# A change to a kernel

A Trainium2 kernel in raw Bass. Each change is traced through the code before it is run; then its result is given, and at the end why.

## The inputs

From the reference program:

~~~python
kernel_name = 'mk_conv_seq_d2_conv_nchw128_r2_345388'
~~~

The reference program's inputs, by name, type and shape:

~~~text
x: float32 [8, 64, 64, 64]
L0_conv_gn_g: float32 [64]
L0_conv_gn_b: float32 [64]
L0_conv_ciw: float32 [64, 64]
L0_conv_cib: float32 [64]
L0_conv_pe: float32 [1000, 64]
L0_conv_ln1g: float32 [64]
L0_conv_ln1b: float32 [64]
L0_conv_wq: float32 [64, 64]
L0_conv_bq: float32 [64]
L0_conv_wk: float32 [64, 64]
L0_conv_bk: float32 [64]
L0_conv_wv: float32 [64, 64]
L0_conv_bv: float32 [64]
L0_conv_win: float32 [192, 64]
L0_conv_bin_: float32 [192]
L0_conv_wout: float32 [64, 64]
L0_conv_bout: float32 [64]
L0_conv_ln2g: float32 [64]
L0_conv_ln2b: float32 [64]
L0_conv_w1: float32 [128, 64]
L0_conv_b1: float32 [128]
L0_conv_w2: float32 [128, 64]
L0_conv_b2: float32 [128]
L0_conv_w3: float32 [64, 128]
L0_conv_b3: float32 [64]
L0_conv_cow: float32 [64, 64]
L0_conv_cob: float32 [64]
L1_conv_w1: float32 [64, 64, 3, 3]
L1_conv_b1: float32 [64]
L1_conv_w2: float32 [64, 64, 3, 3]
L1_conv_b2: float32 [64]
~~~

## The kernel

This version passes the check below. Parts that the changes do not touch are left out, as marked.

~~~python
import concourse.bass as bass
from concourse import mybir
from contextlib import ExitStack
B, C, HW = 8, 64, 64
HEADS = 8
HD = C // HEADS
HID = 2 * C
PIX = HW * HW
TILE = 2 * HW
TILES = PIX // TILE
PAIRS = B // 2
P = 2 * C
SLOTS = HW // 2 + 1
PADW = HW + 2
STEPS = 3
H_STEP = 1.0 / 3.0
TAPS = 3
PRODS = 4
DUO = HW // 2
# ... lines 20 to 23 left out
def wait(eng, sem, n):
    if isinstance(n, int) and n <= 0:
        return
    eng.wait_ge(sem, n)
def setup_weights(nc, d, top):
    with ExitStack() as ctx:
        def sb(name, shape, dt=F32):
            return ctx.enter_context(nc.sbuf_tensor(name, shape, dt))
        def ps(name, shape):
            return ctx.enter_context(nc.psum_tensor(name, shape, F32))
        def sem(name):
            return ctx.enter_context(nc.semaphore(name))
# ... lines 36 to 49 left out
        cw2 = sb("cw2", [C, TAPS * TAPS, 2, C])
# ... lines 51 to 58 left out
        convf = sb("convf", [P, 2, TAPS, P])
        convu = sb("convu", [P, 2, PRODS, P])
        outer = sb("outer", [P, 2, P])
        xst = top["xs"][:, :, :, :].rearrange("p b s w -> p (b s w)")
# ... lines 63 to 75 left out
        core_loaded, rest_loaded, pe_done, dve_done = sem("core_loaded"), sem("rest_loaded"), sem("pe_done"), sem("dve_done")
        taps_loaded, cw2_done, taps_mm, convf_zero = sem("taps_loaded"), sem("cw2_done"), sem("taps_mm"), sem("convf_zero")
        convf_out, outer_done, sides_done, scaled = sem("convf_out"), sem("outer_done"), sem("sides_done"), sem("scaled")
        whi_done, wlo_done, wcat_act = sem("whi_done"), sem("wlo_done"), sem("wcat_act")
        xin = [sem(f"xin{p}") for p in range(PAIRS)]
        rs_ready, beta_moved = sem("rs_ready"), sem("beta_moved")
# ... lines 82 to 89 left out
        core = [
            (win[:, :, :], d["L0_conv_win"].rearrange("(t o) i -> o t i", t=3)),
            (top["consts"][:, :], d["consts"][:, 0:K_GRP]), (group[:, :], d["consts"][:, K_GRP:K_END]),
            (wout2[:, :, :], twice("L0_conv_wout")), (cow2[:, :, :], twice("L0_conv_cow")),
            (pen[:, :], d["L0_conv_pe"][0:B, :]),
            (wqkv[:, 0, :], d["L0_conv_wq"]), (wqkv[:, 1, :], d["L0_conv_wk"]), (wqkv[:, 2, :], d["L0_conv_wv"]),
# ... lines 96 to 101 left out
        rest = [(top["cols"][C * k:C * k + C, 0:1], column("L0_conv_ln2g")) for k in range(2)]
# ... lines 103 to 106 left out
        rest += [(top["cols"][:, col:col + 1], column(name)) for col, name in ((2, "L0_conv_b1"), (3, "L0_conv_b2"))]
        rest += [(top["cols"][C * k:C * k + C, col:col + 1], column(name)) for k in range(2) for col, name in
                 ((1, "L0_conv_bout"), (4, "L0_conv_cob"), (6, "L1_conv_b1"), (7, "L1_conv_b2"))]
        taps = [(cw[k][:, :, :], d[f"L1_conv_w{k + 1}"].rearrange("o i a b -> o i (a b)")) for k in range(2)]
        all_core, all_rest = 16 * len(core), 16 * len(rest)
        at = {}
        block = ctx.enter_context(nc.Block())
        def x_pair(p):
            return d["x"][2 * p:2 * p + 2].rearrange("b c h w -> (b c) (h w)")
        blocks = [(ky, a, b, slot) for ky in range(TAPS) for a in range(2) for b in range(2) for slot in range(2)
# ... lines 117 to 123 stand in the diff
                    .then_inc(cw2_done, 1)
            act.wait_ge(taps_mm, k + 1)
            act.wait_ge(convf_zero, k + 1)
            for ky, a, b, slot in blocks:
                ra, rb = slice(C * a, C * a + C), slice(C * b, C * b + C)
                act.activation(convf[ra, slot, :, rb], pt[3 + ky][ra, 0:TAPS * C].rearrange("p (t o) -> p t o", t=TAPS),
# ... lines 130 to 153 stand in the diff
            n = [0]
            def link(ins, name=None):
                n[0] += 1
                ins.then_inc(dve_done, 1)
                dve.wait_ge(dve_done, n[0])
                if name:
                    at[name] = n[0]
            def gn_chunks():
# ... lines 162 to 173 left out
            def low_weights(i):
                dve.wait_ge(wcat_act, i + 1)
                link(dve.scalar_tensor_tensor(top["wcat_lo"][0:C, i, :], wall[:, :], ga[:, i:i + 1],
                                              top["wcat_hi"][0:C, i, :].bitcast(F32), ALU.mult, ALU.subtract))
            link(dve.memset(ones1[:, :], 1.0))
            link(dve.memset(gexp[:, :], -0.5))
            link(dve.memset(top["half"][:, :], -0.5))
# ... lines 181 to 186 left out
            for k, col in enumerate((LN1B, BQ, BK, BV)):
# ... lines 188 to 191 left out
            for k in range(2):
                half = slice(C * k, C * k + C)
                link(dve.tensor_copy(top["woutT"][half, half], pt[1][half, 0:C]))
# ... lines 195 to 206 left out
            for k in range(2):
                cols = slice(C * (k + 1), C * (k + 2))
                link(dve.tensor_copy(basis[:, cols].rearrange("p (e h) -> p e h", h=HEADS),
# ... lines 210 to 218 left out
            link(dve.tensor_scalar(top["w1T"][:, :], w1raw[:, :], top["cols"][:, 0:1], None, ALU.mult))
# ... lines 220 to 222 left out
            link(dve.tensor_tensor(top["cols"][:, 4:5], pt[2][:, 0:1], top["cols"][:, 4:5], ALU.add))
            link(dve.tensor_tensor(top["cols"][:, 2:3], pt[2][:, 8:9], top["cols"][:, 2:3], ALU.add))
            link(dve.tensor_scalar(top["cols"][:, 8:9], top["cols"][:, 7:8], H_STEP, None, ALU.mult), "small")
# ... lines 226 to 253 left out
        def _(sp):
            for dst, src in core[0::2]:
                sp.dma_start(dst, src).then_inc(core_loaded, 16)
            for p in range(PAIRS):
                sp.dma_start(xst[:, PIX * p:PIX * (p + 1)], x_pair(p)).then_inc(xin[p], 16)
            sp.dma_start(top["xt"][:, :, :], d["x"].rearrange("b c h w -> c b (h w)")[:, :, 0:TILE])\
                .then_inc(top["xt_in"], 16)
            sp.wait_ge(dve_done, at["beta"])
            for part, weights in enumerate((top["wcat_hi"], top["wcat_lo"])):
                sp.dma_start(weights[C:C + 1, :, :].bitcast(F32), beta[:, part, :].bitcast(F32)).then_inc(beta_moved, 16)
            sp.wait_ge(beta_moved, 32)
        @block.scalar
        def _(act):
            for dst, src in core[1::2]:
                act.dma_start(dst, src).then_inc(core_loaded, 16)
            act.wait_ge(taps_loaded, 16 * len(taps))
            for k in range(2):
                conv_weights_act(act, k)
            act.wait_ge(dve_done, at["ga"])
            for i in range(B):
                act.activation(top["wcat_hi"][0:C, i, :], wall[:, :], ACT.Identity, scale=ga[:, i:i + 1])\
                    .then_inc(wcat_act, 1)
        @block.gpsimd
        def _(pool):
            for dst, src in taps:
                pool.dma_start(dst, src).then_inc(taps_loaded, 16)
            for dst, src in rest:
                pool.dma_start(dst, src).then_inc(rest_loaded, 16)
            for k in range(2):
                conv_weights_pool(pool, k)
            pool.wait_ge(dve_done, at["gvar"])
            pool.tensor_tensor(ga[:, :], gvar[:, :], gexp[:, :], ALU.pow).then_inc(rs_ready, 1)
        @block.tensor
        def _(pe):
            def need(name):
# ... lines 289 to 340 left out
def attention_block(nc, d, top):
    with ExitStack() as ctx:
        def sb(name, shape, dt=F32):
            return ctx.enter_context(nc.sbuf_tensor(name, shape, dt))
        def ps(name, shape):
            return ctx.enter_context(nc.psum_tensor(name, shape, F32))
        def sem(name):
            return ctx.enter_context(nc.semaphore(name))
        N = PAIRS * TILE
        S = B * B * HEADS
# ... lines 351 to 381 left out
        xhi_done, xlo_done, rows_zeroed = sem("xhi_done"), sem("xlo_done"), sem("rows_zeroed")
        xr_in = [sem("xr_in0"), sem("xr_in1")]
        qkv_mm, scoresT_mm, scores_mm, av_mm = sem("qkv_mm"), sem("scoresT_mm"), sem("scores_mm"), sem("av_mm")
        z1_mm, cen2_mm, g_mm, var2_mm = sem("z1_mm"), sem("cen2_mm"), sem("g_mm"), sem("var2_mm")
        rstd2_mm, a_mm, out_mm = sem("rstd2_mm"), sem("a_mm"), sem("out_mm")
        raw_out, scoresT_out, z_out, z1_out = sem("raw_out"), sem("scoresT_out"), sem("z_out"), sem("z1_out")
        sq2_out, cen2_out, exp_out, gelu_out = sem("sq2_out"), sem("cen2_out"), sem("exp_out"), sem("gelu_out")
        stats_done, tiny_done, smax_done, shift_done = sem("stats_done"), sem("tiny_done"), sem("smax_done"), sem("shift_done")
        den_done, rden_done, qkv_done, p1_dve = sem("den_done"), sem("rden_done"), sem("qkv_done"), sem("p1_dve")
        p2_dve, tn2_done, gated_done, x_done = sem("p2_dve"), sem("tn2_done"), sem("gated_done"), sem("x_done")
        var2_done = sem("var2_done")
        rstd1_done, rstd2_done, attn_done = sem("rstd1_done"), sem("rstd2_done"), sem("attn_done")
        p1_pool, p2_pool = sem("p1_pool"), sem("p2_pool")
        ident, center = top["consts"][:, K_ID:K_ID + P], top["consts"][:, K_CEN:K_CEN + P]
        cmean = top["consts"][:, K_MEAN:K_MEAN + P]
        cols = top["cols"]
# ... lines 398 to 400 left out
        xs = top["xs"]
        def upto(n):
            return min(n, TILES) if isinstance(n, int) else n
        def p1_product(eng, k, i, es=slice(0, HD)):
# ... lines 405 to 462 left out
        tkeep_out = sem("tkeep_out")
# ... lines 464 to 466 left out
        def pe_g(pe, t, k, e):
            if e == 1:
                wait(pe, shift_done, upto(t + 2))
            half = slice(C * e, C * e + C)
            pe.matmul((b6, b3)[e][:, :], top["w2T"][half, :], z1[k][half, :], start=True, stop=True).then_inc(g_mm, 1)
# ... lines 472 to 485 left out
        rrep_done = sem("rrep_done")
        def pe_a(pe, t, e):
# ... lines 488 to 492 left out
            half = slice(C * e, C * e + C)
            pe.matmul((b4, b6)[e][:, :], top["w1T"][half, :], tn2[half, :], start=True, stop=True).then_inc(a_mm, 1)
# ... lines 495 to 498 left out
        def pe_cow(pe, t, k, e):
            if isinstance(t, int):
                wait(pe, x_done, 4 * t)
            half = slice(C * e, C * e + C)
# ... lines 503 to 509 left out
        def act_xhi(act, t):
            act.wait_ge(xt_in, 16 * (t + 1))
            wait(act, qkv_mm, 4 * t)
            act.activation(top["xt_hi"][0:C, :, :], top["xt"][:, :, :], ACT.Identity).then_inc(xhi_done, 1)
        def pool_xlo(pool, t):
            pool.wait_ge(xhi_done, t + 1)
            wait(pool, xlo_done, 2 * t)
            for half in range(2):
                imgs = slice(half * B // 2, (half + 1) * B // 2)
                pool.tensor_tensor(top["xt_lo"][0:C, imgs, :], top["xt"][:, imgs, :],
                                   top["xt_hi"][0:C, imgs, :].bitcast(F32), ALU.subtract).then_inc(xlo_done, 1)
# ... lines 521 to 529 left out
        def act_scores_t(act, t):
            wait(act, scoresT_mm, t + 1)
            wait(act, scores_mm, t)
            act.activation(scoresT[:, :, :].rearrange("p a b -> p (a b)"), b2[:, :], ACT.Identity).then_inc(scoresT_out, 1)
        def act_keep(act, t, k):
            wait(act, raw_out, 4 * (t + 1))
            wait(act, z1_mm, t)
            act.activation(tkeep[:, :, :], traw[k][:, :, :], ACT.Identity).then_inc(tkeep_out, 1)
        def act_z(act, t):
            wait(act, av_mm, t + 1)
            wait(act, z1_mm, t)
            act.activation(z[:, :], b4[:, :], ACT.Identity).then_inc(z_out, 1)
        def act_z1(act, t, k):
            wait(act, z1_mm, t + 1)
            act.activation(z1[k][:, :], b6[:, :], ACT.Identity, bias=cols[:, 1:2]).then_inc(z1_out, 1)
        def act_center(act, t):
# ... lines 546 to 549 left out
            act.activation(cen2[:, :], b4[:, :], ACT.Identity).then_inc(cen2_out, 1)
        def act_exp(act, t):
# ... lines 552 to 554 left out
            act.activation(exps[:, :], shifted[:, :], ACT.Exp, scale=float(HD) ** -0.5).then_inc(exp_out, 1)
        def act_gelu(act, t, e):
            wait(act, g_mm, 2 * t + e + 1)
            wait(act, gated_done, 2 * t + e - 1)
            act.activation(gel[e][:, :], (b6, b3)[e][:, :], ACT.Gelu, bias=cols[:, 3:4]).then_inc(gelu_out, 1)
        def dve_softmax_max(dve, t):
            wait(dve, scores_mm, t + 1)
            wait(dve, rden_done, t)
            view = b3[:, :].rearrange("p (i j h) -> p i h j", i=B, j=B)
            dve.tensor_reduce(smax[:, :].rearrange("p (i h) -> p i h", i=B), view, AX.X, ALU.max).then_inc(smax_done, 1)
# ... lines 565 to 570 left out
        def dve_softmax_sum(dve, t):
            wait(dve, exp_out, t + 1)
            wait(dve, rden_done, t)
            dve.tensor_reduce(den[:, :].rearrange("p (i h) -> p i h", i=B),
                              exps[:, :].rearrange("p (i j h) -> p i h j", i=B, j=B), AX.X, ALU.add).then_inc(den_done, 1)
# ... lines 576 to 584 left out
        def dve_var1(dve, t, step):
            if step == 0:
                wait(dve, stats_done, B * (t + 1))
                wait(dve, rstd1_done, t)
                dve.tensor_tensor(tiny[:, 0, :], st1[:, :, 1], st1[:, :, 4], ALU.subtract).then_inc(tiny_done, 1)
                dve.tensor_tensor(tiny[:, 1, :], st1[:, :, 2], st1[:, :, 5], ALU.add).then_inc(tiny_done, 1)
            if step == 1:
# ... lines 592 to 594 left out
                dve.tensor_scalar(tiny[:, 1, :], tiny[:, 1, :], 1.0 / C, 1e-5, ALU.mult, ALU.add).then_inc(tiny_done, 1)
            if step == 2:
                wait(dve, tiny_done, 5 * t + 4)
                dve.tensor_tensor(tiny[:, 3, :], tiny[:, 2, :], tiny[:, 1, :], ALU.add).then_inc(tiny_done, 1)
        def dve_qkv(dve, t, k):
# ... lines 600 to 602 left out
            for i in range(B):
                dve.scalar_tensor_tensor(qkv[k][:, i, :], raw[k][:, i, :], rstd1[:, i:i + 1], top["brep"][:, :],
                                         ALU.mult, ALU.add).then_inc(qkv_done, 1)
        def dve_p1(dve, t, k, images):
# ... lines 607 to 610 left out
            p1_product(dve, k, ND, slice(0, HD // 2)).then_inc(p1_dve, 1)
# ... lines 612 to 621 left out
        def dve_var2(dve, t):
            wait(dve, var2_mm, t + 1)
            wait(dve, rstd2_done, t)
            dve.tensor_scalar(var2[:, :], b4[:, ::C], 1e-5, None, ALU.add).then_inc(var2_done, 1)
# ... lines 626 to 630 left out
        def dve_gated(dve, t, e):
# ... lines 632 to 634 left out
            dve.scalar_tensor_tensor(gated[e][:, :], (b4, b6)[e][:, :], cols[:, 2:3], gel[e][:, :], ALU.add, ALU.mult)\
                .then_inc(gated_done, 1)
        def dve_x(dve, t, k, e, rs=(0, 1)):
            if isinstance(t, int):
                dve.wait_ge(xr_in[k], 32 * ((t - k) // 2 + 1))
            else:
                dve.wait_ge(xr_in[k], (t - k) * 16 + 32)
            wait(dve, out_mm, 2 * t + e + 1)
# ... lines 643 to 649 stand in the diff
            wait(pool, tiny_done, 5 * t + 5)
            wait(pool, qkv_done, B * t)
            pool.tensor_tensor(rstd1[:, :], tiny[:, 3, :], top["half"][:, :], ALU.pow).then_inc(rstd1_done, 1)
        def pool_attn(pool, t):
            wait(pool, rden_done, t + 1)
            wait(pool, p2_dve, ND * t)
            wait(pool, p2_pool, NP * t)
            r = rden[:, :].rearrange("p (i h) -> p i h", i=B).unsqueeze(2).broadcast_to([P, B, B, HEADS])
# ... lines 658 to 664 left out
        def pool_rstd2(pool, t):
            wait(pool, var2_done, t + 1)
            wait(pool, rrep_done, t)
            pool.tensor_tensor(rstd2[:, :], var2[:, :], top["half"][:, :], ALU.pow).then_inc(rstd2_done, 1)
        def pool_p1(pool, t, k):
            wait(pool, qkv_done, B * (t + 1))
            wait(pool, scoresT_mm, t)
            for i in range(ND, B):
                p1_product(pool, k, i, slice(HD // 2 if i == ND else 0, HD)).then_inc(p1_pool, 1)
        def sp_xt(sp, t):
            wait(sp, xlo_done, 2 * t)
            src = x_flat[:, :, bass.ds(t * TILE, TILE)]
            sp.dma_start(top["xt"][:, :, :], src).then_inc(xt_in, 16)
        def sp_xr(sp, t, k):
            wait(sp, x_done, 4 * (t - 1))
            for r in range(2):
                half = slice(C * (1 - r), C * (1 - r) + C)
                sp.dma_start(xr[k][half, :, :],
                             x_rows[:, :, bass.ds(2 * t + r, 1), :].rearrange("c b r w -> c b (r w)")).then_inc(xr_in[k], 16)
        def pe_iteration(pe, t, k, new, mid, cur, old, last):
# ... lines 685 to 700 left out
            if cur:
# ... lines 702 to 705 left out
            if cur:
# ... lines 707 to 710 left out
            if cur:
# ... lines 712 to 715 left out
        def act_iteration(act, t, k, new, mid, cur, old, last):
# ... lines 717 to 736 left out
        def dve_iteration(dve, t, k, new, mid, cur, old, last):
# ... lines 738 to 741 left out
            if cur:
# ... lines 743 to 753 left out
            if last:
                dve_x(dve, t - 2, k, 0, (0,))
# ... lines 756 to 758 left out
            for step in range(3):
                if new:
                    dve_var1(dve, t + 2, step)
                if last:
                    dve_x(dve, t - 2, k, *((0, (1,)), (1, (0,)), (1, (1,)))[step])
# ... lines 764 to 768 left out
            if cur:
                dve_var2(dve, t)
        def pool_iteration(pool, t, k, new, mid, cur, old, last):
# ... lines 772 to 775 left out
            if cur:
# ... lines 777 to 783 left out
        def sp_iteration(sp, t, k, new, mid, cur, old, last):
            if not isinstance(t, int) or t + 4 < TILES:
                sp_xt(sp, t + 4)
            if cur:
                sp_xr(sp, t, k)
        def run(eng, iteration):
            def peeled(t):
                exists = [0 <= u < TILES for u in (t + 2, t + 1, t, t - 1, t - 2)]
                iteration(eng, t, t % 2, *exists)
            first, last = 4, TILES - 4
            for t in range(-2, first):
                peeled(t)
            with eng.Fori(first // 2, last // 2) as pair:
                for k in range(2):
                    iteration(eng, pair * 2 + k, k, True, True, True, True, True)
            for t in range(last, TILES + 2):
                peeled(t)
        block = ctx.enter_context(nc.Block())
        @block.tensor
        def _(pe):
            run(pe, pe_iteration)
        @block.scalar
        def _(act):
            act_xhi(act, 0)
# ... lines 808 to 815 stand in the diff
            run(pool, pool_iteration)
        @block.sync
        def _(sp):
            sp_xt(sp, 1)
            run(sp, sp_iteration)
def conv_steps(nc, d, top):
    with ExitStack() as ctx:
        def sb(name, shape, dt=F32):
            return ctx.enter_context(nc.sbuf_tensor(name, shape, dt))
# ... lines 825 to 1075 stand in the diff
                sp_image(sp, img)
            sp.wait_ge(stored, STORED * B)
def program(nc, d):
    with ExitStack() as ctx:
        def sb(name, shape, dt=F32):
# ... lines 1081 to 1089 stand in the diff
            def sbi(name, shape, dt=F32):
                return inner.enter_context(nc.sbuf_tensor(name, shape, dt))
            top.update({
                "consts": sbi("consts", [P, K_GRP]),
                "half": sbi("half", [P, B]),
                "xt": sbi("xt", [C, B, TILE]),
                "xt_hi": sbi("xt_hi", [C + 1, B, TILE], F32R), "xt_lo": sbi("xt_lo", [C + 1, B, TILE], F32R),
                "wcat_hi": sbi("wcat_hi", [C + 1, B, 4 * C], F32R), "wcat_lo": sbi("wcat_lo", [C + 1, B, 4 * C], F32R),
                "woutT": sbi("woutT", [P, P]), "cowT": sbi("cowT", [P, C]),
# ... lines 1099 to 1104 left out
_INS = ["x"] + ["L0_conv_" + n for n in (
    "gn_g gn_b ciw cib pe ln1g ln1b wq bq wk bk wv bv win bin_ wout bout ln2g ln2b w1 b1 w2 b2 w3 b3 cow cob").split()] \
    + ["L1_conv_" + n for n in "w1 b1 w2 b2".split()]
def kernel(**inputs):
# ... lines 1109 to 1114 left out
    for k in range(2):
        half = slice(C * k, C * k + C)
        consts[half, K_CEN + C * k:K_CEN + C * k + C] = np.eye(C) - 1.0 / C
        consts[half, K_MEAN + C * k:K_MEAN + C * k + C] = 1.0 / C
# ... lines 1119 to 1128 left out
    d["out"] = nc.dram_tensor("out_y", (B, C, HW, HW), mb.dt.float32, kind="ExternalOutput").ap()
# ... lines 1130 to 1132 left out
~~~

## The check

Each version is built for the chip and then run in the instruction-level simulator with its race detector on. The run must end, and the outputs must be finite and agree with the reference within bounds. A version can fail by a data race, a semaphore race, a deadlock, NaN or inf, wrong values, a read of memory that it has not written, or a refusal by the build. The simulator fills memory that was never written with NaN and refuses most reads of bytes that still belong to an earlier tile.

## Change 1, to the kernel above

~~~diff
--- before.py
+++ after.py
@@ -117,7 +117,6 @@
                   if 2 * slot + a - b == ky]
         BLOCKS = len(blocks)
         def conv_weights_act(act, k):
-            h = (1.0, H_STEP)[k]
             wait(act, taps_mm, k)
             for half in range(2):
                 act.activation(cw2[:, :, half, :], cw[k][:, :, :].rearrange("o i t -> o t i"), ACT.Identity)\
@@ -130,24 +129,32 @@
                                ACT.Identity).then_inc(convf_out, 1)
             act.wait_ge(convf_out, BLOCKS * (k + 1))
             wait(act, wlo_done, k)
-            act.activation(convu[:, :, 0, :], convf[:, :, 0, :], ACT.Identity, scale=h).then_inc(scaled, 1)
-            act.activation(convu[:, :, 1, :], convf[:, :, 2, :], ACT.Identity, scale=-h).then_inc(scaled, 1)
-            act.wait_ge(sides_done, 2 * (k + 1))
-            act.activation(convu[:, :, 2:4, :], convu[:, :, 2:4, :], ACT.Identity, scale=0.5 * h).then_inc(scaled, 1)
-            act.wait_ge(scaled, 3 * (k + 1))
-            act.activation(top["cwh"][k][:, :, :, :], convu[:, :, :, :], ACT.Identity).then_inc(whi_done, 1)
+            if k == 0:
+                act.activation(convu[:, :, 0, :], convf[:, :, 0, :], ACT.Identity).then_inc(scaled, 1)
+                act.activation(convu[:, :, 1, :], convf[:, :, 2, :], ACT.Identity, scale=-1.0).then_inc(scaled, 1)
+                act.wait_ge(sides_done, 2)
+                act.activation(convu[:, :, 2:4, :], convu[:, :, 2:4, :], ACT.Identity, scale=0.5).then_inc(scaled, 1)
+                act.wait_ge(scaled, 3)
+                act.activation(top["cwh"][0][:, :, :, :], convu[:, :, :, :], ACT.Identity).then_inc(whi_done, 1)
+            else:
+                act.activation(convu[:, :, 0:TAPS, :], convf[:, :, :, :], ACT.Identity, scale=H_STEP).then_inc(scaled, 1)
+                act.wait_ge(scaled, 4)
+                act.activation(top["cwh"][1][:, :, :, :], convu[:, :, 0:TAPS, :], ACT.Identity).then_inc(whi_done, 1)
         def conv_weights_pool(pool, k):
             wait(pool, scaled, 3 * k)
             wait(pool, sides_done, 2 * k)
+            wait(pool, outer_done, k)
             wait(pool, wlo_done, k)
             pool.memset(convf[:, :, :, :], 0.0).then_inc(convf_zero, 1)
             pool.wait_ge(convf_out, BLOCKS * (k + 1))
-            pool.tensor_tensor(outer[:, :, :], convf[:, :, 0, :], convf[:, :, 2, :], ALU.add).then_inc(outer_done, 1)
-            pool.wait_ge(outer_done, k + 1)
-            for j, op in ((2, ALU.add), (3, ALU.subtract)):
-                pool.tensor_tensor(convu[:, :, j, :], outer[:, :, :], convf[:, :, 1, :], op).then_inc(sides_done, 1)
+            if k == 0:
+                pool.tensor_tensor(outer[:, :, :], convf[:, :, 0, :], convf[:, :, 2, :], ALU.add).then_inc(outer_done, 1)
+                pool.wait_ge(outer_done, 1)
+                for j, op in ((2, ALU.add), (3, ALU.subtract)):
+                    pool.tensor_tensor(convu[:, :, j, :], outer[:, :, :], convf[:, :, 1, :], op).then_inc(sides_done, 1)
             pool.wait_ge(whi_done, k + 1)
-            pool.tensor_tensor(top["cwl"][k][:, :, :, :], convu[:, :, :, :], top["cwh"][k][:, :, :, :].bitcast(F32),
+            taps = (PRODS, TAPS)[k]
+            pool.tensor_tensor(top["cwl"][k][:, :, :, :], convu[:, :, 0:taps, :], top["cwh"][k][:, :, :, :].bitcast(F32),
                                ALU.subtract).then_inc(wlo_done, 1)
         @block.vector
         def _(dve):
@@ -643,7 +650,7 @@
             for r in rs:
                 half = slice(C * (1 - r), C * (1 - r) + C)
                 dve.scalar_tensor_tensor(
-                    xs[half, e::2, bass.ds(t + r, 1), :].rearrange("p q s w -> p q (s w)"),
+                    xs[half, e::2, bass.ds(t + r, 1), 1:1 + HW].rearrange("p q s w -> p q (s w)"),
                     out_of(e, r).rearrange("p (q w) -> p q w", q=PAIRS), cols[half, 4:5], xr[k][half, e::2, :],
                     ALU.add, ALU.add).then_inc(x_done, 1)
         def pool_rstd1(pool, t):
@@ -808,8 +815,9 @@
             run(act, act_iteration)
         @block.vector
         def _(dve):
-            dve.memset(xs[0:C, :, 0, :], 0.0).then_inc(rows_zeroed, 1)
-            dve.memset(xs[C:P, :, SLOTS - 1, :], 0.0).then_inc(rows_zeroed, 1)
+            dve.memset(xs[0:C, :, 0, 1:1 + HW], 0.0).then_inc(rows_zeroed, 1)
+            dve.memset(xs[C:P, :, SLOTS - 1, 1:1 + HW], 0.0).then_inc(rows_zeroed, 1)
+            dve.memset(xs[:, :, :, 0:PADW:PADW - 1], 0.0).then_inc(rows_zeroed, 1)
             run(dve, dve_iteration)
         @block.gpsimd
         def _(pool):
@@ -825,251 +833,214 @@
         def sem(name):
             return ctx.enter_context(nc.semaphore(name))
         QA = [(0, 7), (7, 7), (14, 7), (21, 6), (27, 6)]
-        QM = [(8 * q, 8) for q in range(4)]
-        NA, NM = len(QA), len(QM)
-        PER_STEP = NA + NM
-        PER_IMAGE = STEPS * PER_STEP
-        MOST = 8
-        RING = 3
-        tiles = [(s, c, q) for s in range(STEPS) for c in range(2) for q in range((NM, NA)[c])]
+        NA = len(QA)
+        WIDE, CHUNK = 16, 8
+        NW, NC = 2, 4
+        PER_IMAGE = STEPS * NA
+        RING, BANKS = 3, 4
         xs, cols = top["xs"], top["cols"]
         a_hi, a_lo = (sb(n, [P, SLOTS, PRODS, DUO], F32R) for n in ("a_hi", "a_lo"))
-        m_hi, m_lo = (sb(n, [P, SLOTS + 1, PRODS, DUO], F32R) for n in ("m_hi", "m_lo"))
-        m1b = [sb(f"m1b{k}", [P, MOST, DUO]) for k in range(RING)]
-        duo = [sb(f"duo{k}", [P, 2, MOST, DUO]) for k in range(RING)]
-        hidden = [sb(f"hidden{k}", [P, MOST, PADW]) for k in range(RING)]
-        mixed = [sb(f"mixed{k}", [P, MOST, PRODS, DUO]) for k in range(RING)]
-        cur = sb("cur", [P, SLOTS, PADW])
-        banks = [[ctx.enter_context(nc.psum_tensor(f"conv{k}_{h}", [P, 2, MOST, DUO], F32)) for h in range(2)]
-                 for k in range(4)]
-        zeroed, conv_mm, m1_out, sums_done, duo_done = sem("zeroed"), sem("conv_mm"), sem("m1_out"), sem("sums_done"), sem("duo_done")
-        relu_done, x_added, mix03_done, mix12_done = sem("relu_done"), sem("x_added"), sem("mix03_done"), sem("mix12_done")
-        hi03_done, hi12_done, lo03_done, lo12_done = sem("hi03_done"), sem("hi12_done"), sem("lo03_done"), sem("lo12_done")
+        h_hi, h_lo = (sb(n, [P, SLOTS + 1, PADW], F32R) for n in ("h_hi", "h_lo"))
+        m1b = [sb(f"m1b{k}", [P, WIDE, DUO]) for k in range(NW)]
+        y = [sb(f"y{k}", [P, WIDE, HW]) for k in range(NW)]
+        mixed = [sb(f"mixed{k}", [P, 7, PRODS, DUO]) for k in range(RING)]
+        wino = ctx.enter_context(nc.psum_tensor("wino", [P, PRODS, WIDE, DUO], F32))
+        flat = [ctx.enter_context(nc.psum_tensor(f"flat{k}", [P, CHUNK, HW], F32)) for k in range(BANKS)]
+        zeroed, m1_mm, m2_mm, m03_mm, flat_mm = sem("zeroed"), sem("m1_mm"), sem("m2_mm"), sem("m03_mm"), sem("flat_mm")
+        m1_out, sums_done, y_done, x_added = sem("m1_out"), sem("sums_done"), sem("y_done"), sem("x_added")
+        h_hi_done, h_lo_done, mix_done = sem("h_hi_done"), sem("h_lo_done"), sem("mix_done")
+        a_hi_done, a_lo_done = sem("a_hi_done"), sem("a_lo_done")
         result_done, stored = sem("result_done"), sem("stored")
-        fetched, staged = sem("fetched"), sem("staged")
-        ZEROED = 1 + 4 + RING
-        def slot_tile(slots, last):
-            return [q for q, (s0, cnt) in enumerate(slots) if s0 <= last < s0 + cnt][0]
-        def bank_free(n):
-            before = [k for k in range(n) if k % 4 == n % 4]
-            return before[-1] + 1 if before else [k for k in range(PER_IMAGE) if k % 4 == n % 4][-1] + 1 - PER_IMAGE
+        ZEROED = 4
+        def steps(img, s):
+            return img * STEPS + s
         def pairs(view):
             return view.rearrange("p s (j two) -> p two s j", two=2)
-        def stored_tile(img, s0, cnt):
-            return xs[:, bass.ds(img, 1), s0:s0 + cnt, :].rearrange("p b s w -> p (b s) w")
-        def fetch(act, q, x):
+        def image(img):
+            return xs[:, bass.ds(img, 1), :, :].rearrange("p b s w -> p (b s) w")
+        def mixes(last, s):
+            return not (last and s == STEPS - 1)
+        def product(pe, q, j):
+            k = 0
+            for slot in range(2):
+                for w, x in ((top["cwh"][0], a_hi), (top["cwh"][0], a_lo), (top["cwl"][0], a_hi)):
+                    m = pe.matmul(wino[:, j, :, :], w[:, slot, j, :],
+                                  x[:, WIDE * q + slot:WIDE * q + slot + WIDE, j, :], start=(k == 0), stop=(k == 5))
+                    k += 1
+            return m
+        def pe_wino(pe, img, s, q):
+            g = steps(img, s)
+            n = g * NW + q
+            pe.wait_ge(a_lo_done, g * NA + (3, 5)[q])
+            wait(pe, m1_out, n)
+            product(pe, q, 2).then_inc(m1_mm, 1)
+            wait(pe, sums_done, n * 2)
+            product(pe, q, 3).then_inc(m2_mm, 1)
+            wait(pe, y_done, n)
+            product(pe, q, 0)
+            product(pe, q, 1).then_inc(m03_mm, 1)
+        def freed(img, k):
+            if k >= BANKS:
+                return img * PER_IMAGE + k - BANKS + 1
+            return img * PER_IMAGE - PER_IMAGE + [j for j in range(PER_IMAGE) if j % BANKS == k][-1] + 1
+        def pe_flat(pe, img, s, q):
             s0, cnt = QA[q]
-            act.activation(cur[:, s0:s0 + cnt, 1:1 + HW], x, ACT.Identity).then_inc(fetched, 1)
-        def target(n):
-            s, c, q = tiles[n]
-            s0, cnt = (QM, QA)[c][q]
-            hi, lo = ((m_hi, m_lo), (a_hi, a_lo))[c]
-            s0 += 1 - c
-            return hi[:, s0:s0 + cnt, :, :], lo[:, s0:s0 + cnt, :, :], cnt
-        def mixes(last, n):
-            return not (last and n >= PER_IMAGE - NA)
-        def mix03(eng, src, cnt, v, r):
-            if not (isinstance(v, int) and v < RING):
-                eng.wait_ge(lo03_done, v - RING + 1)
-            eng.tensor_tensor(mixed[r][:, 0:cnt, 0:2, :].rearrange("p s two j -> p two s j"),
-                              pairs(src[:, :, 0:HW]), pairs(src[:, :, 2:2 + HW]), ALU.subtract).then_inc(mix03_done, 1)
-        def mix12(eng, src, cnt, v, r):
-            if not (isinstance(v, int) and v < RING):
-                eng.wait_ge(lo12_done, v - RING + 1)
-            even = src[:, :, 1:1 + HW].rearrange("p s (j two) -> p s j two", two=2)[:, :, :, 0]
-            odd = src[:, :, 1:1 + HW].rearrange("p s (j two) -> p s j two", two=2)[:, :, :, 1]
-            eng.tensor_tensor(mixed[r][:, 0:cnt, 2, :], even, odd, ALU.add).then_inc(mix12_done, 1)
-            eng.tensor_tensor(mixed[r][:, 0:cnt, 3, :], odd, even, ALU.subtract).then_inc(mix12_done, 1)
-        def act_hi03(act, exists, n, v, r):
-            if exists:
-                hi, lo, cnt = target(n)
-                act.wait_ge(mix03_done, v + 1)
-                act.activation(hi[:, :, 0:2, :], mixed[r][:, 0:cnt, 0:2, :], ACT.Identity).then_inc(hi03_done, 1)
-        def act_hi12(act, exists, n, v, r):
-            if exists:
-                hi, lo, cnt = target(n)
-                act.wait_ge(mix12_done, 2 * v + 2)
-                act.activation(hi[:, :, 2:4, :], mixed[r][:, 0:cnt, 2:4, :], ACT.Identity).then_inc(hi12_done, 1)
-        def dve_lo(dve, n, v, r):
-            hi, lo, cnt = target(n)
-            dve.wait_ge(hi03_done, v + 1)
-            dve.tensor_tensor(lo[:, :, 0:2, :], mixed[r][:, 0:cnt, 0:2, :], hi[:, :, 0:2, :].bitcast(F32),
-                              ALU.subtract).then_inc(lo03_done, 1)
-        def pool_lo(pool, n, v, r):
-            hi, lo, cnt = target(n)
-            pool.wait_ge(hi12_done, v + 1)
-            pool.tensor_tensor(lo[:, :, 2:4, :], mixed[r][:, 0:cnt, 2:4, :], hi[:, :, 2:4, :].bitcast(F32),
-                               ALU.subtract).then_inc(lo12_done, 1)
-        def pe_image(pe, img, first):
-            base = img * PER_IMAGE
-            for n, (s, c, q) in enumerate(tiles):
-                need = bank_free(n)
-                if not (first and need <= 0):
-                    pe.wait_ge(duo_done, base + need)
-                s0, cnt = (QM, QA)[c][q]
-                if c == 0:
-                    v = s * PER_STEP + slot_tile(QA, s0 + cnt)
-                else:
-                    v = s * PER_STEP + NA + slot_tile(QM, min(s0 + cnt - 1, SLOTS - 2))
-                pe.wait_ge(lo03_done, base + v + 1)
-                pe.wait_ge(lo12_done, base + v + 1)
-                hi, lo = ((a_hi, a_lo), (m_hi, m_lo))[c]
-                wh, wl = top["cwh"][c], top["cwl"][c]
-                for j in range(PRODS):
-                    k = 0
-                    for slot in range(2):
-                        for w, x in ((wh, hi), (wh, lo), (wl, hi)):
-                            m = pe.matmul(banks[n % 4][j // 2][:, j % 2, 0:cnt, :], w[:, slot, j, :],
-                                          x[:, s0 + slot:s0 + slot + cnt, j, :], start=(k == 0), stop=(k == 5))
-                            k += 1
-                m.then_inc(conv_mm, 1)
-        def act_m1(act, img, n, first):
-            s, c, q = tiles[n]
-            cnt = (QM, QA)[c][q][1]
-            act.wait_ge(conv_mm, img * PER_IMAGE + n + 1)
-            if not (first and n < RING):
-                act.wait_ge(sums_done, 2 * (img * PER_IMAGE + n - RING + 1))
-            act.activation(m1b[n % RING][:, 0:cnt, :], banks[n % 4][1][:, 0, 0:cnt, :], ACT.Identity,
-                           bias=cols[:, (6, 8)[c]:(7, 9)[c]]).then_inc(m1_out, 1)
-        def act_result(act, img, n, last):
-            s, c, q = tiles[n]
+            k = s * NA + q
+            pe.wait_ge(h_lo_done, steps(img, s) * NC + min(s0 + cnt - 1, SLOTS - 2) // CHUNK + 1)
+            wait(pe, x_added, freed(img, k))
+            i = 0
+            for w, x in ((top["cwh"][1], h_hi), (top["cwh"][1], h_lo), (top["cwl"][1], h_hi)):
+                for slot in range(2):
+                    for kx in range(TAPS):
+                        m = pe.matmul(flat[k % BANKS][:, 0:cnt, :], w[:, slot, kx, :],
+                                      x[:, s0 + slot:s0 + slot + cnt, kx:kx + HW], start=(i == 0), stop=(i == 17))
+                        i += 1
+            m.then_inc(flat_mm, 1)
+        def pe_image(pe, img):
+            for s in range(STEPS):
+                for q in range(NW):
+                    pe_wino(pe, img, s, q)
+                for q in range(NA):
+                    pe_flat(pe, img, s, q)
+        def act_m1(act, img, s, q):
+            n = steps(img, s) * NW + q
+            act.wait_ge(m1_mm, n + 1)
+            wait(act, sums_done, (n - NW + 1) * 2)
+            act.activation(m1b[q][:, :, :], wino[:, 2, :, :], ACT.Identity, bias=cols[:, 6:7]).then_inc(m1_out, 1)
+        def act_hidden(act, img, s, q):
+            act.wait_ge(y_done, steps(img, s) * NW + q + 1)
+            for c in range(2):
+                s0 = WIDE * q + CHUNK * c
+                act.activation(h_hi[:, 1 + s0:1 + s0 + CHUNK, 1:1 + HW], y[q][:, CHUNK * c:CHUNK * (c + 1), :], ACT.Relu)\
+                    .then_inc(h_hi_done, 1)
+        def act_a_hi(act, g, s, q):
             s0, cnt = QA[q]
-            act.wait_ge(x_added, img * (XA * STEPS) + XA * s + adds(q + 1))
-            act.activation(stored_tile(img, s0, cnt), cur[:, s0:s0 + cnt, 1:1 + HW], ACT.Relu).then_inc(result_done, 1)
-            if not last:
-                act.wait_ge(staged, img * NA + q + 1)
-                act.wait_ge(result_done, img * NA + q + 1)
-                fetch(act, q, hidden[n % RING][:, 0:cnt, 1:1 + HW])
-        def act_image(act, img, first, last):
-            base = img * PER_IMAGE
-            for n, (s, c, q) in enumerate(tiles):
-                s0, cnt = (QM, QA)[c][q]
-                act_m1(act, img, n, first)
-                if c == 1 and s == STEPS - 1 and not last:
-                    act.activation(hidden[n % RING][:, 0:cnt, 1:1 + HW], stored_tile(img + 1, s0, cnt), ACT.Identity)\
-                        .then_inc(staged, 1)
-                act_hi12(act, mixes(last, n - 2), n - 2, base + n - 2 + NA, (n - 2 + NA) % RING)
-                act_hi03(act, mixes(last, n - 1), n - 1, base + n - 1 + NA, (n - 1 + NA) % RING)
-                if c == 0:
-                    act.wait_ge(duo_done, base + n + 1)
-                    act.activation(pairs(hidden[n % RING][:, 0:cnt, 1:1 + HW]), duo[n % RING][:, :, 0:cnt, :], ACT.Relu)\
-                        .then_inc(relu_done, 1)
-                elif s == STEPS - 1:
-                    if q > 0:
-                        act_result(act, img, n - 1, last)
-                    if q == NA - 1:
-                        act_result(act, img, n, last)
-        XA = NA + 2
-        def adds(q):
-            return q + (q >= 1) + (q == NA)
-        def dve_image(dve, img, first, last):
-            base = img * PER_IMAGE
-            for n, (s, c, q) in enumerate(tiles):
-                s0, cnt = (QM, QA)[c][q]
-                y = duo[n % RING]
-                dve.wait_ge(m1_out, base + n + 1)
-                for half, op in ((0, ALU.add), (1, ALU.subtract)):
-                    dve.tensor_tensor(y[:, half, 0:cnt, :], m1b[n % RING][:, 0:cnt, :], banks[n % 4][1][:, 1, 0:cnt, :],
-                                      op).then_inc(sums_done, 1)
-                dve.wait_ge(sums_done, 2 * (base + n + 1))
-                dve.tensor_tensor(y[:, :, 0:cnt, :], y[:, :, 0:cnt, :], banks[n % 4][0][:, :, 0:cnt, :], ALU.add)\
-                    .then_inc(duo_done, 1)
-                if mixes(last, n - 1):
-                    dve_lo(dve, n - 1, base + n - 1 + NA, (n - 1 + NA) % RING)
-                if c == 1:
-                    dve.wait_ge(duo_done, base + n + 1)
-                    if s == 0:
-                        dve.wait_ge(fetched, img * NA + q + 1)
-                    parts = [(slice(0, P), s0, cnt)]
-                    if q == 0:
-                        parts = [(slice(C, P), 0, 1), (slice(0, P), 1, cnt - 1)]
-                    if q == NA - 1:
-                        parts = [(slice(0, P), s0, cnt - 1), (slice(0, C), SLOTS - 1, 1)]
-                    for part, p0, pc in parts:
-                        xv = pairs(cur[part, p0:p0 + pc, 1:1 + HW])
-                        dve.tensor_tensor(xv, xv, y[part, :, p0 - s0:p0 - s0 + pc, :], ALU.add).then_inc(x_added, 1)
-                if mixes(last, n):
-                    mix03(dve, source(dve, img, n), cnt, base + n + NA, (n + NA) % RING)
-        def source(eng, img, n):
-            s, c, q = tiles[n]
-            s0, cnt = (QM, QA)[c][q]
-            if c == 0:
-                eng.wait_ge(relu_done, img * (NM * STEPS) + NM * s + q + 1)
-                return hidden[n % RING][:, 0:cnt, :]
-            if s < STEPS - 1:
-                eng.wait_ge(x_added, img * (XA * STEPS) + XA * s + adds(q + 1))
-            else:
-                eng.wait_ge(staged, img * NA + q + 1)
-                return hidden[n % RING][:, 0:cnt, :]
-            return cur[:, s0:s0 + cnt, :]
-        def pool_image(pool, img, first, last):
-            base = img * PER_IMAGE
-            for n, (s, c, q) in enumerate(tiles):
-                if mixes(last, n - 2):
-                    pool_lo(pool, n - 2, base + n - 2 + NA, (n - 2 + NA) % RING)
-                if mixes(last, n):
-                    cnt = (QM, QA)[c][q][1]
-                    mix12(pool, source(pool, img, n), cnt, base + n + NA, (n + NA) % RING)
-        def first_mix(eng, mix, split, lag):
-            for q, (s0, cnt) in enumerate(QA):
-                eng.wait_ge(fetched, q + 1)
-                mix(eng, cur[:, s0:s0 + cnt, :], cnt, q, q % RING)
-                if q < NA - lag:
-                    split(eng, PER_IMAGE - NA + q, q, q % RING)
+            act.wait_ge(mix_done, g * NA + q + 1)
+            act.activation(a_hi[:, s0:s0 + cnt, :, :], mixed[(s * NA + q) % RING][:, 0:cnt, :, :], ACT.Identity).then_inc(a_hi_done, 1)
+        def act_result(act, img, q):
+            s0, cnt = QA[q]
+            act.wait_ge(x_added, img * PER_IMAGE + (STEPS - 1) * NA + q + 1)
+            view = image(img)[:, s0:s0 + cnt, 1:1 + HW]
+            act.activation(view, view, ACT.Relu).then_inc(result_done, 1)
+        def act_image(act, img, last):
+            for s in range(STEPS):
+                for q in range(NW):
+                    act_m1(act, img, s, q)
+                    act_hidden(act, img, s, q)
+                if mixes(last, s):
+                    act.wait_ge(m03_mm, (steps(img, s) + 1) * NW)
+                for q in range(NA):
+                    if mixes(last, s):
+                        act_a_hi(act, steps(img, s) + 1, s + 1, q)
+                    if s == STEPS - 1:
+                        act_result(act, img, q)
+        def dve_y(dve, img, s, q):
+            n = steps(img, s) * NW + q
+            dve.wait_ge(m1_out, n + 1)
+            dve.wait_ge(m2_mm, n + 1)
+            wait(dve, h_hi_done, (n - NW + 1) * 2)
+            even_odd = pairs(y[q][:, :, :])
+            for half, op in ((0, ALU.add), (1, ALU.subtract)):
+                dve.tensor_tensor(even_odd[:, half], m1b[q][:, :, :], wino[:, 3, :, :], op).then_inc(sums_done, 1)
+            dve.wait_ge(m03_mm, n + 1)
+            dve.wait_ge(sums_done, (n + 1) * 2)
+            dve.tensor_tensor(even_odd, even_odd, wino[:, 0:2, :, :], ALU.add).then_inc(y_done, 1)
+        def dve_h_lo(dve, img, s, q):
+            for c in range(2):
+                s0 = WIDE * q + CHUNK * c
+                dve.wait_ge(h_hi_done, steps(img, s) * NC + q * 2 + c + 1)
+                dve.scalar_tensor_tensor(h_lo[:, 1 + s0:1 + s0 + CHUNK, 1:1 + HW], y[q][:, CHUNK * c:CHUNK * (c + 1), :], 0.0,
+                                         h_hi[:, 1 + s0:1 + s0 + CHUNK, 1:1 + HW].bitcast(F32), ALU.max, ALU.subtract)\
+                    .then_inc(h_lo_done, 1)
+        def dve_x(dve, img, s, q):
+            s0, cnt = QA[q]
+            k = s * NA + q
+            dve.wait_ge(flat_mm, img * PER_IMAGE + k + 1)
+            parts = [(slice(0, P), s0, cnt)]
+            if q == 0:
+                parts = [(slice(C, P), 0, 1), (slice(0, P), 1, cnt - 1)]
+            if q == NA - 1:
+                parts = [(slice(0, C), SLOTS - 1, 1), (slice(0, P), s0, cnt - 1)]
+            for part, p0, pc in parts:
+                view = xs[part, bass.ds(img, 1), p0:p0 + pc, 1:1 + HW].rearrange("p b s w -> p (b s) w")
+                m = dve.scalar_tensor_tensor(view, flat[k % BANKS][part, p0 - s0:p0 - s0 + pc, :], cols[part, 8:9], view,
+                                             ALU.add, ALU.add)
+            m.then_inc(x_added, 1)
+        def dve_mix(dve, src, g, s, q):
+            s0, cnt = QA[q]
+            r = mixed[(s * NA + q) % RING]
+            wait(dve, a_lo_done, g * NA + q - RING + 1)
+            x = src[:, s0:s0 + cnt, :]
+            dve.tensor_tensor(r[:, 0:cnt, 0:2, :].rearrange("p s two j -> p two s j"),
+                              pairs(x[:, :, 0:HW]), pairs(x[:, :, 2:2 + HW]), ALU.subtract)
+            even_odd = pairs(x[:, :, 1:1 + HW])
+            dve.tensor_tensor(r[:, 0:cnt, 2, :], even_odd[:, 0], even_odd[:, 1], ALU.add)
+            dve.tensor_tensor(r[:, 0:cnt, 3, :], even_odd[:, 1], even_odd[:, 0], ALU.subtract).then_inc(mix_done, 1)
+        def dve_a_lo(dve, g, s, q):
+            s0, cnt = QA[q]
+            dve.wait_ge(a_hi_done, g * NA + q + 1)
+            dve.tensor_tensor(a_lo[:, s0:s0 + cnt, :, :], mixed[(s * NA + q) % RING][:, 0:cnt, :, :],
+                              a_hi[:, s0:s0 + cnt, :, :].bitcast(F32), ALU.subtract).then_inc(a_lo_done, 1)
+        def dve_image(dve, img, last):
+            for s in range(STEPS):
+                for q in range(NW):
+                    dve_y(dve, img, s, q)
+                    dve_h_lo(dve, img, s, q)
+                g = steps(img, s) + 1
+                for q in range(NA):
+                    dve_x(dve, img, s, q)
+                    if mixes(last, s):
+                        if s < STEPS - 1:
+                            dve.wait_ge(x_added, img * PER_IMAGE + s * NA + q + 1)
+                            dve_mix(dve, image(img), g, s + 1, q)
+                        else:
+                            dve_mix(dve, image(img + 1), g, s + 1, q)
+                        if q > 0:
+                            dve_a_lo(dve, g, s + 1, q - 1)
+                if mixes(last, s):
+                    dve_a_lo(dve, g, s + 1, NA - 1)
         out = d["out"].rearrange("b c (p r) w -> b r c p w", r=2)
-        STORED = 16 * 2 * NM
+        STORED = 16 * 2 * NC
         def sp_image(sp, img):
-            for q in range(NM):
-                s0 = 8 * q
-                sp.wait_ge(result_done, img * NA + slot_tile(QA, s0 + 8) + 1)
-                sp.dma_start(out[bass.ds(img, 1), 0, :, s0:s0 + 8, :].rearrange("b c p w -> (b c) p w"),
-                             xs[C:P, bass.ds(img, 1), s0:s0 + 8, :].rearrange("c b p w -> c (b p) w")).then_inc(stored, 16)
-                sp.dma_start(out[bass.ds(img, 1), 1, :, s0:s0 + 8, :].rearrange("b c p w -> (b c) p w"),
-                             xs[0:C, bass.ds(img, 1), s0 + 1:s0 + 9, :].rearrange("c b p w -> c (b p) w")).then_inc(stored, 16)
+            for q in range(NC):
+                s0 = CHUNK * q
+                need = [k for k, (a, cnt) in enumerate(QA) if a <= s0 + CHUNK < a + cnt][0] + 1
+                sp.wait_ge(result_done, img * NA + need)
+                sp.dma_start(out[bass.ds(img, 1), 0, :, s0:s0 + CHUNK, :].rearrange("b c p w -> (b c) p w"),
+                             image(img)[C:P, s0:s0 + CHUNK, 1:1 + HW]).then_inc(stored, 16)
+                sp.dma_start(out[bass.ds(img, 1), 1, :, s0:s0 + CHUNK, :].rearrange("b c p w -> (b c) p w"),
+                             image(img)[0:C, s0 + 1:s0 + 1 + CHUNK, 1:1 + HW]).then_inc(stored, 16)
         block = ctx.enter_context(nc.Block())
         @block.tensor
         def _(pe):
             pe.wait_ge(zeroed, ZEROED)
-            pe_image(pe, 0, True)
+            pe_image(pe, 0)
             with pe.Fori(1, B) as img:
-                pe_image(pe, img, False)
+                pe_image(pe, img)
         @block.scalar
         def _(act):
             act.wait_ge(zeroed, ZEROED)
-            for q in range(2):
-                fetch(act, q, stored_tile(0, *QA[q]))
-            for q in range(NA - 1):
-                if q + 2 < NA:
-                    fetch(act, q + 2, stored_tile(0, *QA[q + 2]))
-                act_hi03(act, True, PER_IMAGE - NA + q, q, q % RING)
-                if q < NA - 2:
-                    act_hi12(act, True, PER_IMAGE - NA + q, q, q % RING)
-            act_image(act, 0, True, False)
+            for q in range(NA):
+                act_a_hi(act, 0, 0, q)
+            act_image(act, 0, False)
             with act.Fori(1, B - 1) as img:
-                act_image(act, img, False, False)
-            act_image(act, B - 1, False, True)
+                act_image(act, img, False)
+            act_image(act, B - 1, True)
         @block.vector
         def _(dve):
-            dve.memset(cur[:, :, 0:PADW:PADW - 1], 0.0).then_inc(zeroed, 1)
-            for t in (m_hi, m_lo):
-                dve.memset(t[:, 0, :, :].bitcast(F32), 0.0).then_inc(zeroed, 1)
-                dve.memset(t[:, SLOTS, :, :].bitcast(F32), 0.0).then_inc(zeroed, 1)
-            for t in hidden:
-                dve.memset(t[:, :, 0:PADW:PADW - 1], 0.0).then_inc(zeroed, 1)
+            for t in (h_hi, h_lo):
+                dve.memset(t[:, :, 0:PADW:PADW - 1].bitcast(F32), 0.0).then_inc(zeroed, 1)
+                dve.memset(t[:, 0:SLOTS + 1:SLOTS, 1:1 + HW].bitcast(F32), 0.0).then_inc(zeroed, 1)
             dve.wait_ge(zeroed, ZEROED)
-            first_mix(dve, mix03, dve_lo, 1)
-            dve_image(dve, 0, True, False)
+            for q in range(NA):
+                dve_mix(dve, image(0), 0, 0, q)
+                if q > 0:
+                    dve_a_lo(dve, 0, 0, q - 1)
+            dve_a_lo(dve, 0, 0, NA - 1)
+            dve_image(dve, 0, False)
             with dve.Fori(1, B - 1) as img:
-                dve_image(dve, img, False, False)
-            dve_image(dve, B - 1, False, True)
-        @block.gpsimd
-        def _(pool):
-            pool.wait_ge(zeroed, ZEROED)
-            first_mix(pool, mix12, pool_lo, 2)
-            pool_image(pool, 0, True, False)
-            with pool.Fori(1, B - 1) as img:
-                pool_image(pool, img, False, False)
-            pool_image(pool, B - 1, False, True)
+                dve_image(dve, img, False)
+            dve_image(dve, B - 1, True)
         @block.sync
         def _(sp):
             with sp.Fori(0, B) as img:
@@ -1081,9 +1052,9 @@
             return ctx.enter_context(nc.sbuf_tensor(name, shape, dt))
         top = {
             "cols": sb("cols", [P, 9]),
-            "cwh": [sb(f"cwh{k}", [P, 2, PRODS, P], F32R) for k in range(2)],
-            "cwl": [sb(f"cwl{k}", [P, 2, PRODS, P], F32R) for k in range(2)],
-            "xs": sb("xs", [P, B, SLOTS, HW]),
+            "cwh": [sb(f"cwh{k}", [P, 2, (PRODS, TAPS)[k], P], F32R) for k in range(2)],
+            "cwl": [sb(f"cwl{k}", [P, 2, (PRODS, TAPS)[k], P], F32R) for k in range(2)],
+            "xs": sb("xs", [P, B, SLOTS, PADW]),
         }
         top["xt_in"] = ctx.enter_context(nc.semaphore("xt_in"))
         with ExitStack() as inner:
~~~

### Trace

1. Hunks in order.
   - `conv_weights_act`/`conv_weights_pool`: for k=1, `convu` holds only three scaled taps. Semaphores `scaled`, `sides_done`, `outer_done`, `wlo_done`.
   - Attention `dve_x` and memsets: `xs` gains a zero column at each side; `rows_zeroed` gets a third increment.
   - `conv_steps`: conv 1 stays Winograd in PSUM `wino`; conv 2 becomes direct in four `flat` banks. New `h_hi/h_lo`, `y`; no gpsimd block.
   - `program`: `cwh[1]`, `cwl[1]` shrink; `xs` is `[P, B, SLOTS, PADW]`.

2. Setup semaphores. `scaled` gets 3 at k=0 and 1 at k=1, so `act.wait_ge(scaled, 4)` is met exactly. At k=1 Act overwrites `convu` after `wait(act, wlo_done, 1)`, which follows Pool's last read. Pool's second memset of `convf` waits `scaled` 3, `sides_done` 2 and `outer_done` 1, covering all its readers. Local `taps` in `conv_weights_pool` shadows nothing that function reads. Shapes `[P,2,3,P]` agree on both sides.

3. Does the `xs` pitch break the staging view? `xst` is flattened; x uses 4·4096 = 16384 elements of 8·33·66 = 17424. In attention, `xs[..., bass.ds(t + r, 1), 1:1 + HW]` groups (s w) with s of size 1; the old `stored_tile` grouped a size-1 b the same way with a sliced s. The three memsets cover slot 0 low, slot 32 high and columns 0 and 65, none of which `dve_x` writes. Waits on `rows_zeroed` lie in left-out lines, if any.

4. Space. `conv_steps` totals about 69696 (`xs`) + 14336 (weights) + 33792 (a) + 17952 (h) + 4096 (m1b) + 8192 (y) + 10752 (mixed), about 159 KB, well under 208 KiB. `xs` grows 2112 bytes and weights shrink 2048, so the earlier blocks grow by 64. PSUM: `wino` has four j planes of 16·32·4 = 2048 bytes, one bank each; `flat` takes four more. Eight banks, full but fitting; each matmul output stays in one bank.

5. Geometry. `xs` slot s holds row 2s-1 low and 2s high. Hidden n holds rows 2n and 2n+1 from a-slots n, n+1; it is stored at h slot n+1. Conv 2 at slot s reads h slots s, s+1, rows 2s-2 to 2s+1, giving ky = 2·slot+a-b, the rule in `blocks`. Column c of h sits at c+1, so `kx:kx + HW` reads c+kx-1. The invalid halves (slot 0 low, slot 32 high) are skipped by `parts`. H_STEP is in the weights and in `cols[:, 8:9]`. For conv 1, y0 = m0+m1+m2 and y1 = m1-m2+m3, with -1.0 on product 1 and 0.5 on the sides; the bias enters both through `m1b`.

6. Unwritten memory. PE reads h slots 0..33 and columns 0..65. `0:SLOTS + 1:SLOTS` is 0 and 33; `0:PADW:PADW - 1` is 0 and 65; the interior is written in four chunks of 8 at 1..32. `zeroed` reaches 4, equal to `ZEROED`. a-slots 0..32 are all in `QA`.

7. `pe_wino`, first trip: q=0 reads a-slots 0..16, tiles 0..2, waiting 3; q=1 reads 16..32, waiting 5. Bank 2 is rewritten after `m1_out` n, bank 3 after `sums_done` 2n, banks 0 and 1 after `y_done` n. At n=1 these are 1, 2, 1, each emitted for n=0. DVE reads bank 3 after `m2_mm` n+1 and banks 0,1 after `m03_mm` n+1. The two-bank read is allowed: the Trainium skill's advanced details page says trn2 reads several PSUM banks in one instruction. Only one input is PSUM.

8. `pe_flat`: q=0 needs chunk 6//8+1 = 1; q=1, 13//8+1 = 2; q=2, 20//8+1 = 3; q=3, 26//8+1 = 4; q=4, 31//8+1 = 4. Bank reuse: k=4 waits `x_added` 1; at image 1, k=0 waits 13 (j=12), k=3 waits 12 (j=11). For image 0 the values are at or below zero and skipped. k=14 waits 11. All agree with one increment per `dve_x`.

9. Could `h_hi` be overwritten while PE reads it? Act waits `y_done` of the next step; DVE reaches that only after five waits on `flat_mm`. Closed, and the same chain protects `h_lo`. Rewriting `y` needs DVE's earlier `h_lo` read done: `pe_flat` waited `h_lo_done`, and DVE waited `flat_mm`; Act's read is covered by `h_hi_done` 2(n-1). `m1b` waits `sums_done` 2(n-1).

10. `a_hi` is rewritten after `m03_mm` (steps+1)·2; `a_lo` follows `a_hi_done`. `mixed` index (s·5+q)%3 is continuous because 15%3 = 0, also with s=3 at an image change. `a_lo_done` v-2 frees the slot and has been issued by then: before mix q, a_lo up to q-2 is in the queue.

11. Deadlock? Step 0: PE product 2, Act `m1_out`, PE product 3, DVE sums, PE 0/1, `y_done`, Act relu, DVE `h_lo`. Then PE flat(q), `dve_x`(q), mix(q), Act a_hi(q), DVE a_lo(q) after mix q+1. On s=2 Act does a_hi(q), then `act_result` needing `x_added` q+1, already issued ahead of mix(q). The last image skips mixing on both engines. No cycle.

12. Increments thinned out: `dve_mix` signals only on its third op, and `dve_x` only on its last part, while mix then reads the first part's bytes. Is the unsignalled write ordered? The reader waits on a later DVE op's completion. The PSUM page of the Trainium skill calls the VectorE queue strict FIFO, and the VectorE page says a next op does not start until the pipe empties, but warns that a direct same-engine read-after-write needs a semaphore or an intervening op. Here the semaphore belongs to a later op, so both stand between writer and reader. The residual risk is a detector that tracks each op separately.

13. `act_result` touches image img while DVE mixes img+1. Store: s0=24 needs slot 32, tile 4, `result_done` 5 per image. `stored` reaches 16·2·4·8 = 1024. Pads are not stored. `h_lo` = max(y,0) - h_hi is the right residue, all SBUF operands at partition 0. In `dve_x`, output, PSUM input, column and view share a start partition, 0 or 64.

14. Weighing: every count, shape and bank reuse closes. The riskiest new access is `dve_mix` reading the first part of `dve_x`, closed by `dve.wait_ge(x_added, img * PER_IMAGE + s * NA + q + 1)` together with in-order VectorE execution. If anything fails, a reported data race there is likeliest; the forecast is a pass.

Verdict before the run: it passes the check (chance of passing: 77 in 100).

### Result

The version passed the check. It also gave the right result on a Trainium2 chip.

## Why change 1 passed

A near version failed with a data race:

~~~text
RaceCondition: Single-core race (core 0)
WRITE(xs) without proper synchronization with prior op WRITE(xs) which is DVE instruction #91, but this WRITE is only synchronized with DVE instructions through #90.
Prior Instruction I-2512 : DVE Memset out=[dt.float32@xs_set:[[17424, 64], [2178, 8], [1, 66]]] mode=Const constant=0  update:S[rows_zeroed]++1
Current Instruction I-2514 : DVE Memset out=[dt.float32@xs_set:[[17424, 128], [66, 264], [65, 2]]] mode=Const constant=0  update:S[rows_zeroed]++1
~~~

From that version to this one (the hunks that bear on the fault; 7 others are left out):

~~~diff
--- before.py
+++ after.py
@@ -816,6 +816,6 @@
         @block.vector
         def _(dve):
-            dve.memset(xs[0:C, :, 0, :], 0.0).then_inc(rows_zeroed, 1)
-            dve.memset(xs[C:P, :, SLOTS - 1, :], 0.0).then_inc(rows_zeroed, 1)
+            dve.memset(xs[0:C, :, 0, 1:1 + HW], 0.0).then_inc(rows_zeroed, 1)
+            dve.memset(xs[C:P, :, SLOTS - 1, 1:1 + HW], 0.0).then_inc(rows_zeroed, 1)
             dve.memset(xs[:, :, :, 0:PADW:PADW - 1], 0.0).then_inc(rows_zeroed, 1)
             run(dve, dve_iteration)
@@ -1030,11 +1031,11 @@
             for t in (h_hi, h_lo):
                 dve.memset(t[:, :, 0:PADW:PADW - 1].bitcast(F32), 0.0).then_inc(zeroed, 1)
-                dve.memset(t[:, 0:SLOTS + 1:SLOTS, :].bitcast(F32), 0.0).then_inc(zeroed, 1)
+                dve.memset(t[:, 0:SLOTS + 1:SLOTS, 1:1 + HW].bitcast(F32), 0.0).then_inc(zeroed, 1)
             dve.wait_ge(zeroed, ZEROED)
             for q in range(NA):
-                dve_mix(dve, image(0), q)
+                dve_mix(dve, image(0), 0, 0, q)
                 if q > 0:
-                    dve_a_lo(dve, q - 1, q - 1)
-            dve_a_lo(dve, NA - 1, NA - 1)
+                    dve_a_lo(dve, 0, 0, q - 1)
+            dve_a_lo(dve, 0, 0, NA - 1)
             dve_image(dve, 0, False)
             with dve.Fori(1, B - 1) as img:
~~~

The easiest place to break is the zeroing of `xs`. The attention block's three DVE memsets run with no wait between them. In this version they touch disjoint bytes. `xs[0:C, :, 0, 1:1 + HW]` and `xs[C:P, :, SLOTS - 1, 1:1 + HW]` take columns 1 to 64, and `xs[:, :, :, 0:PADW:PADW - 1]` takes columns 0 and 65.

The near version wrote whole rows of 66. Its message pairs I-2512 (64 partitions, 8 images, 66 columns: slot 0, low half) with I-2514 (128 partitions, 264 slots, 2 columns). Both write columns 0 and 65 of slot 0 in the low half. I-2514 is synchronized only through #90, while I-2512 is #91.

The rule comes from the message: two overlapping DVE writes need a semaphore wait or an explicit drain between them even on one engine, and an increment without a wait does not order them. The Trainium skill's VectorE page says the pipeline flush does not make a same-engine read-after-write safe; it does not settle this write-after-write of equal zeros.

The `h_hi` and `h_lo` memsets had the same overlap at slots 0 and 33. `1:1 + HW` removes it there too. A report on that pair is likely but not run.

The trace in hindsight. The forecast was right. Steps 7 to 12 decided it: bank reuse, ring counts and the late increments of `dve_x` and `dve_mix` were recounted and hold. Two steps are incomplete. Step 3 lists the regions the `xs` memsets cover but never asks whether they intersect. Step 6 does the same for `h_hi` and `h_lo`, so the real risk was not closed. The result settles step 12's doubt about the detector for the single signals in `dve_x` and `dve_mix`: it accepted a wait on a later DVE operation. Step 3 left any `rows_zeroed` wait to unprinted lines.

To carry over. When a change adds a memset of border columns beside memsets of border rows on one engine with no wait between them, intersect their ranges at the corners: the race detector reports overlapping writes even when both store zero.
